# A change to a kernel

A Trainium2 kernel in raw Bass. Each change is traced through the code before it is run; then its result is given, and at the end why.

## The inputs

From the reference program:

~~~python
kernel_name = 'mk_early_fusion_d1_tok_img512_r4_ea23ac'
~~~

The reference program's inputs, by name, type and shape:

~~~text
x: float32 [32, 3, 224, 224]
txt: float32 [32, 77, 128]
L0_tok_w: float32 [128, 768]
L0_tok_b: float32 [128]
L0_attn_w_qkv: float32 [384, 128]
L0_attn_b_qkv: float32 [384]
L0_attn_w_pre: float32 [8, 8]
L0_attn_w_post: float32 [8, 8]
L0_attn_w_out: float32 [128, 128]
L0_attn_b_out: float32 [128]
L0_ffn_Wg: float32 [128, 8]
L0_ffn_W1: float32 [8, 128, 512]
L0_ffn_b1: float32 [8, 512]
L0_ffn_W2: float32 [8, 512, 128]
L0_ffn_b2: float32 [8, 128]
L0_ffn_ln_g: float32 [128]
L0_ffn_ln_b: float32 [128]
L0_ffn_out_g: float32 [128]
L0_ffn_out_b: float32 [128]
~~~

## The kernel

This version passes the check below. Parts that the changes do not touch are left out, as marked.

~~~python
import numpy as np
import concourse.bass as bass
from concourse import mybir
from contextlib import ExitStack
B, C, IMG, P16 = 32, 3, 224, 16
HP = IMG // P16
TXT, D, NH, DH = 77, 128, 8, 16
NE, FH = 8, 512
NPATCH = HP * HP
N = NPATCH + TXT
R = NPATCH // 2
NT = 3
# ... lines 13 to 24 left out
TILES = (2 * B * N + NE * 127) // 128
# ... lines 26 to 29 left out
def early_fusion_kernel(nc, x, txt, w_tok, w_qkvr, b_qkr, b_v, w_pre, w_post, w_out, b_out, w_gate,
# ... lines 31 to 36 left out
    with ctx:
        def sb(name, shape, dt=f32):
            return ctx.enter_context(nc.sbuf_tensor(name, shape, dt))
# ... lines 40 to 47 left out
        wout = sb("wout", [D, D])
        bout = sb("bout", [R, D])
        wgate = sb("wgate", [D, NE])
        w1hi = sb("w1hi", [D, NE * FH], f32r)
        w1lo = sb("w1lo", [D, NE * FH], f32r)
        b1hl = sb("b1hl", [2, NE * FH], f32r)
        w2s = sb("w2s", [128, NE * FC * D])
        b2hl = sb("b2hl", [2, NE * D], f32r)
        lng = sb("lng", [D, 1])
        lnb = sb("lnb", [D, 1])
        outg = sb("outg", [R, D])
        outb = sb("outb", [R, D])
        cosT = sb("cosT", [D, 2, NP])
        idn = sb("idn", [128, 128])
        iot = sb("iot", [R, NE])
        mhalf = sb("mhalf", [R, NT])
        epsT = sb("epsT", [R, NT])
        mone = sb("mone", [R, NT])
        one3 = sb("one3", [R, NT])
        pk = sb("pk", [2, 2])
        one2 = sb("one2", [2, 128])
        ones2 = sb("ones2", [2, 128], f32r)
        cst = sb("cst", [R, 4, NT, NE])
        trf = sb("trf", [R, 2, R])
        trb = sb("trb", [R, 2, R], bf16)
        stage = sb("stage", [128, 2, 2048])
        xt = sb("xt", [KR + 1, HP * IMG])
# ... lines 75 to 81 stand in the diff
        xn = sb("xn", [R, NT, D])
        xnT = sb("xnT", [D, NP])
        xnR = sb("xnR", [D, 128 // RK, RK])
        rc = sb("rc", [D, 2, NP])
        rsn = sb("rsn", [D, 2, NP])
        qT = sb("qT", [D, 2, NP])
        kT = sb("kT", [D, NP])
        khi = sb("khi", [D, 2, NP], f32r)
        klo = sb("klo", [D, 2, NP], f32r)
        QR = 2
        qhi = sb("qhi", [D, QR, NP], f32r)
        qlo = sb("qlo", [D, QR, NP], f32r)
        V = sb("V", [128, FULL + 1, D])
        VP = sb("VP", [128, NH, FULL, D])
        VR = sb("VR", [128, NR, D])
        nmax = sb("nmax", [R, NH * NT])
        esum = sb("esum", [R, NH * NT])
        rsum = sb("rsum", [R, NH * NT])
        E = sb("E", [R, EB, NT, NP])
        ER = sb("ER", [R, NR, NT, 128])
        AT = sb("AT", [128, 2, FULL, NP])
        ATR = sb("ATR", [128, NR, NP])
        oT = sb("oT", [D, NP])
        H1 = sb("H1", [R, NT, D])
        mv2 = sb("mv2", [R, NT, 2])
        nr2 = sb("nr2", [R, 2, NT])
        kept = sb("kept", [R, B, 2, NT])
# ... lines 109 to 114 left out
        gl = sb("gl", [R, NT, NE])
# ... lines 116 to 132 left out
        slf = sb("slf", [R, 2, NT])
# ... lines 134 to 141 left out
        tabf = sb("tabf", [1, 4, TILES])
# ... lines 143 to 172 left out
        names = """tok_weights qkv_weights small_weights w1_loaded w2_loaded b1_loaded setup_gpsimd setup_vector vp_rest
            weights_rounded bias_steps x_loaded txt_loaded kept_h norm_kept rest av_rest tok_ps xnT_ps qk_ps v_ps h0 bn1 bn2 bn3
            stats1 stats2 stats3 rstd1 rstd1_steps xn xnT_sb hb rope qk_sb k_hi k_lo q_hi q_lo vb vp scores_ps
            max exp recip probs probsT_ps probsT_sb av_ps attn_sb proj_ps h1 rstd2 rstd2_steps y2 xhat x2T_ps
            x2T_sb gate_ps gate_sb top8 logit_gap gap_exp conf_steps masks both share_steps routed_cols rank_ps pos_steps pos_read
            slots scat0 scat1 table_steps table_ready tails row0 row1 row2 row3 xT_ps xa x_hi x_lo hidden_ps
            gelu hT_ps hT_sb out_ps out_sb cols place out0 out1 out2 out3 in0 in1 in2 in3 nr3 y3 t3
            rstd3 rstd3_steps carried residual3 c3 fin st0 st1 st2 st3"""
        S = {n: sem(n) for n in names.split()}
# ... lines 182 to 188 left out
        def behind(i, g, lag, has):
            if g < lag:
                return (i - 1, g - lag + NH) if has["res"] else None
# ... lines 192 to 194 left out
        def steps(eng, step):
            def peeled(i):
                step(i, i % 2, dict(attn=i < B, emb=i < B - 1, res=1 <= i <= B, rout=i >= 2, late=i >= 3,
                                     load=i < B - 2))
            every = dict(attn=True, emb=True, res=True, rout=True, late=True, load=True)
# ... lines 200 to 206 left out
        def slots(eng, total, stages, by_expert=()):
# ... lines 208 to 241 left out
        def _(sp):
# ... lines 243 to 252 left out
            def load_txt(b):
                if below(b, 1):
                    sp.wait_ge(S["setup_gpsimd"], 1)
                else:
                    sp.wait_ge(S["xn"], b)
                    sp.wait_ge(S["hb"], b)
# ... lines 259 to 268 left out
            def step(i, par, has):
                if has["load"]:
                    load(i + 2)
                if has["res"]:
# ... lines 273 to 278 left out
            sp.wait_ge(S["table_ready"], 1)
# ... lines 280 to 292 left out
            slots(sp, TILES, [(0, load_tile)])
# ... lines 294 to 305 left out
            def store(k, p):
                sp.wait_ge(S["fin"], k + 1)
                for t in range(NT):
                    n = R if t < 2 else TXT
                    sp.dma_start(out[k, t * R:t * R + n, :], fin[p][0:n, t, :]).then_inc(S[f"st{p}"], 16)
            slots(sp, B, [(3, load_image), (0, store)])
            for u in range(UP):
                sp.wait_ge(S[f"st{u}"], 12 * B)
        @block.gpsimd
        def _(pool):
# ... lines 316 to 319 left out
            g_.memset(mhalf[:], -0.5)
# ... lines 321 to 329 left out
            def norm1(b):
# ... lines 331 to 333 left out
                g_.tensor_tensor(rs1[:], rs1[:], mhalf[:], ALU.pow).then_inc(S["rstd1"], 1)
            def hb(b, par):
                pool.wait_ge(S["h0"], b + 1)
                pool.wait_ge(S["txt_loaded"], 16 * (b + 1))
                if not below(b, 2):
                    pool.wait_ge(S["h1"], b - 1)
                g_.tensor_tensor(HB[:, par], H0[:], bout[:].unsqueeze(1).broadcast_to([R, NT, D]),
                                 ALU.add).then_inc(S["hb"], 1)
            def rope_add(b, par, n):
                pool.wait_ge(S["rope"], 4 * b + 2 * n + 2)
                if n == 0:
                    if not below(b, 2):
                        pool.wait_ge(S["q_lo"], NH * (b - 1))
                    dst = qT[:, par]
                else:
                    if not below(b, 1):
                        pool.wait_ge(S["k_hi"], b)
                        pool.wait_ge(S["k_lo"], b)
                    dst = kT[:]
                g_.tensor_tensor(dst, rc[:, n, :], rsn[:, n, :], ALU.add).then_inc(S["qk_sb"], 1)
# ... lines 354 to 367 left out
                r, at = g * RK // 128, g * RK % 128
                if at == 0 and not below(i, 1):
                    pool.wait_ge(S["probsT_ps"], AC * (i - 1) + (AC // NR) * (r + 1))
                g_.tensor_tensor(ER[:, r, :, at:at + RK], E[:, g % EB, :, FULL * 128:FULL * 128 + RK],
                                 rsum[:, NT * g:NT * g + NT].unsqueeze(2).broadcast_to([R, NT, RK]), ALU.mult
                                 ).then_inc(S["rest"], 1)
            def norm2(b):
                st = S["rstd2_steps"]
                pool.wait_ge(S["stats2"], b + 1)
                g_.tensor_tensor(tv2[:, 0], mv2[:, :, 1], epsT[:], ALU.add).then_inc(st, 1)
                pool.wait_ge(st, 6 * b + 1)
                g_.tensor_tensor(nr2[:, 0], tv2[:, 0], mhalf[:], ALU.pow).then_inc(st, 1)
                pool.wait_ge(st, 6 * b + 2)
                g_.tensor_tensor(nm2[:], mv2[:, :, 0], nr2[:, 0], ALU.mult)
                g_.tensor_tensor(tv2[:, 1], mv2[:, :, 1], nr2[:, 0], ALU.mult).then_inc(st, 1)
                pool.wait_ge(st, 6 * b + 3)
                g_.tensor_tensor(nr2[:, 1], nm2[:], mone[:], ALU.mult).then_inc(S["rstd2"], 1)
                g_.tensor_tensor(tv2[:, 2], tv2[:, 1], nr2[:, 0], ALU.mult).then_inc(st, 1)
                pool.wait_ge(st, 6 * b + 4)
                g_.tensor_tensor(tv2[:, 0], tv2[:, 2], epsT[:], ALU.add).then_inc(st, 1)
                pool.wait_ge(st, 6 * b + 5)
                g_.tensor_tensor(rr2[:], tv2[:, 0], mhalf[:], ALU.pow).then_inc(st, 1)
            def shares(j):
                st = S["share_steps"]
                pool.wait_ge(S["gap_exp"], j + 1)
                g_.tensor_tensor(ed1[:], ed[:], one3[:], ALU.add).then_inc(st, 1)
                pool.wait_ge(st, 5 * j + 1)
# ... lines 395 to 400 stand in the diff
                pool.wait_ge(st, 5 * j + 4)
                g_.tensor_tensor(cm[:].rearrange("p k t e -> p (k t) e"), mk[:].rearrange("p k t e -> p (k t) e"),
                                 cf[:].rearrange("p k t -> p (k t)").unsqueeze(2).broadcast_to([R, 2 * NT, NE]),
                                 ALU.mult)
                g_.tensor_tensor(dd[:], ms[:], tokb[:], ALU.mult).then_inc(st, 1)
            def routed_columns(j, par):
                pool.wait_ge(S["share_steps"], 5 * j + 5)
                pool.wait_ge(S["xhat"], j + 1)
                g_.tensor_tensor(xr[:, par, :, D:D + NE], cm[:, 0], cm[:, 1], ALU.add)
                g_.tensor_tensor(xr[:, par, :, D + NE:ROW], dd[:], mk[:, 1], ALU.add)
                g_.tensor_scalar(tokb[:], tokb[:], 2.0 * N, None, ALU.add).then_inc(S["routed_cols"], 1)
            def scatter(j, par, k):
                if k == 0:
                    pool.wait_ge(S["slots"], j + 1)
                    pool.wait_ge(S["xhat"], j + 1)
                    carry_wait(par)
                for t in range(NT):
                    rows = R if t < 2 else TXT
                    g_.indirect_dma_start(
                        out=routed, out_offset=bass.IndirectOffsetOnAxis(ap=slu[0:rows, par, k, t:t + 1], axis=0),
                        in_=xr[0:rows, par, t, :], in_offset=None).then_inc(S[f"scat{par}"], 16)
            norm1(0)
            hb(0, 0)
            rope_add(0, 0, 0)
            rope_add(0, 0, 1)
            vpost(0, range(4))
            vpost_rest(0, 0)
            def step(i, par, has):
                for g in range(NH):
                    head = behind(i, g, 1, has)
                    if head:
                        rest(*head)
                    if g == 1 and has["late"]:
                        scatter(i - 3, 1 - par, 1)
                    if g == 2:
                        if has["emb"]:
                            norm1(i + 1)
                        if has["attn"]:
                            vpost(i, (4, 5))
                    if g == 3 and has["attn"]:
                        vpost(i, (6, 7))
# ... lines 442 to 461 stand in the diff
            def scatter_out(t, u):
                if not below(t, UP):
                    pool.wait_ge(S["carried"], t - UP + 1)
                pool.wait_ge(S["out_sb"], t + 1)
                pool.wait_ge(S["place"], t + 1)
                carry_wait(2 + u).then_inc(S["carried"], 1)
                g_.indirect_dma_start(
                    out=results.rearrange("n (k d) -> (n k) d", k=2),
                    out_offset=bass.IndirectOffsetOnAxis(ap=du[:, u, :], axis=0), in_=OT[:, u, :], in_offset=None,
                    bounds_check=2 * B * N - 1, oob_is_err=False).then_inc(S[f"out{u}"], 16)
            slots(pool, TILES, [(0, scatter_out)])
            def residual3(k, p):
                pool.wait_ge(S["y3"], k + 1)
                g_.tensor_tensor(H3[p], H3[p], outb[:].unsqueeze(1).broadcast_to([R, NT, D]), ALU.add
                                 ).then_inc(S["residual3"], 1)
            def norm3(k, p):
                pool.wait_ge(S["stats3"], k + 1)
                g_.tensor_tensor(rs3[:, p], mv3[:, p, :, 1], epsT[:], ALU.add).then_inc(S["rstd3_steps"], 1)
                pool.wait_ge(S["rstd3_steps"], k + 1)
                g_.tensor_tensor(rs3[:, p], rs3[:, p], mhalf[:], ALU.pow).then_inc(S["rstd3"], 1)
            slots(pool, B, [(1, residual3), (0, norm3)])
        @block.scalar
        def _(act):
            for a in range(2):
                act.dma_start(stage[:, a, :], w1[:, a * 2048:(a + 1) * 2048]).then_inc(S["w1_loaded"], 16)
            for dst, src in ((w2s, w2), (pk, pick), (tio, tiota), (tailt, tail)):
                act.dma_start(dst[:], src).then_inc(S["w2_loaded"], 16)
# ... lines 489 to 556 left out
                    last = nc.scalar.activation(y2[:, t, :], H1[:, t, :], ACT.Identity, bias=nr2[:, 1, t:t + 1],
                                                scale=nr2[:, 0, t:t + 1])
                last.then_inc(S["y2"], 1)
            def xhat(j, par):
                act.wait_ge(S["y2"], j + 1)
                act.wait_ge(S["rstd2_steps"], 6 * j + 6)
                if not below(j, 2):
                    act.wait_ge(S[f"scat{par}"], 48 * (j - par))
                for t in range(NT):
                    last = nc.scalar.activation(xr[:, par, t, 0:D], y2[:, t, :], ACT.Copy, scale=rr2[:, t:t + 1])
                last.then_inc(S["xhat"], 1)
            normedT(0)
            k_hi(0, 0)
            q_hi(0, 0, 0)
            q_hi(0, 0, 1)
            def step(i, par, has):
                for g in range(NH):
                    if has["attn"]:
                        probs(i, g)
                    head = behind(i, g, 2, has)
                    if head:
                        probsT(*head)
                        if head[1] % 4 == 3:
                            restT(head[0], head[1] // 4)
                    if g == 2 and has["res"]:
                        attn_out(i - 1)
                    if g < NH - 2 and has["attn"]:
# ... lines 584 to 590 stand in the diff
                        x2_T(i - 2)
                    if g == 3 and has["emb"]:
                        normedT(i + 1)
                    if g == 5 and has["res"]:
                        normed2(i - 1)
                    if g == 6 and has["emb"]:
                        k_hi(i + 1, 1 - par)
                    if g == 7 and has["res"]:
                        xhat(i - 1, 1 - par)
            steps(act, step)
            def affine(t, u):
                act.wait_ge(S["xT_ps"], t + 1)
                if not below(t, 2):
                    act.wait_ge(S["x_lo"], t - 1)
                nc.scalar.activation(xa[:, u % 2], PS[:, u % 2, 0:D], ACT.Identity, bias=lnb[:, 0:1],
                                     scale=lng[:, 0:1]).then_inc(S["xa"], 1)
            def gelu(t, u):
                act.wait_ge(S["hidden_ps"], t + 1)
                if not below(t, 2):
                    act.wait_ge(S["hT_ps"], t - 1)
                nc.scalar.activation(hs[:, u % 2], PS[:, 2 + u % 2, :], ACT.Gelu_apprx_tanh).then_inc(S["gelu"], 1)
            def result(t, u):
                act.wait_ge(S["out_ps"], t + 1)
                act.wait_ge(S["cols"], t + 1)
                if not below(t, UP):
                    act.wait_ge(S[f"out{u}"], 4 * (t - u))
                nc.scalar.activation(OT[:, u], PS[:, 6 + u % 2, 0:D], ACT.Copy, scale=cd[:, u, 0:1]
                                     ).then_inc(S["out_sb"], 1)
            slots(act, TILES, [(2, affine), (1, gelu), (-1, result)])
# ... lines 620 to 628 left out
            slots(act, B, [(0, normed3)])
        @block.vector
        def _(dve):
# ... lines 632 to 637 left out
            dve.wait_ge(S["setup_vector"], 2)
            v.tensor_copy(ones2[:], one2[:]).then_inc(S["setup_vector"], 1)
            dve.wait_ge(S["setup_vector"], 3)
            for a in range(2):
                v.tensor_tensor(w1lo[:, a * 2048:(a + 1) * 2048], stage[:, a, :],
                                w1hi[:, a * 2048:(a + 1) * 2048].bitcast(f32),
                                ALU.subtract).then_inc(S["weights_rounded"], 1)
            dve.wait_ge(S["w2_loaded"], 64)
            tmp = VP[0:2].rearrange("p h t d -> p (h t d)")
            bs = S["bias_steps"]
            for n, (dst, src, loaded) in enumerate(((b1hl[:, 0:2048], stage[0:2, 0], 32),
                                                    (b1hl[:, 2048:4096], stage[0:2, 1], 32),
                                                    (b2hl[:], stage[0:2, 0, 0:NE * D], 48))):
                cols = dst.shape[1]
                dve.wait_ge(S["b1_loaded"], loaded)
                v.tensor_copy(dst, src).then_inc(bs, 1)
                dve.wait_ge(bs, 4 * n + 1)
                v.tensor_tensor(tmp[:, 0:cols], src, dst.bitcast(f32), ALU.subtract).then_inc(bs, 1)
                dve.wait_ge(bs, 4 * n + 2)
                v.tensor_scalar(src, dst.bitcast(f32), pk[:, 0:1], None, ALU.mult).then_inc(bs, 1)
                dve.wait_ge(bs, 4 * n + 3)
                v.scalar_tensor_tensor(dst, tmp[:, 0:cols], pk[:, 1:2], src, ALU.mult, ALU.add).then_inc(bs, 1)
            dve.wait_ge(S["small_weights"], 16 * NSMALL)
            v.tensor_copy(trb[:], trf[:])
            v.tensor_copy(base[:], cst[:, 2, 0, :]).then_inc(S["setup_vector"], 1)
            def stats(src, mv, b, bn, done):
                for t in range(NT):
# ... lines 665 to 675 stand in the diff
                else:
                    dve.wait_ge(S["hb"], b)
                v.tensor_copy(H0[:, 0:2, :], PS[0:R, MA, 0:2 * D].rearrange("p (t d) -> p t d", t=2)
                              ).then_inc(S["h0"], 1)
                dve.wait_ge(S["txt_loaded"], 16 * (b + 1))
                dve.wait_ge(S["h0"], b + 1)
                stats(H0, mv1, b, S["bn1"], S["stats1"])
            def normed(b):
                dve.wait_ge(S["rstd1"], b + 1)
                if not below(b, 1):
                    dve.wait_ge(S["xnT_ps"], b)
                for t in range(NT):
                    last = v.tensor_scalar(xn[:, t, :], H0[:, t, :], mv1[:, t, 0:1], rs1[:, t:t + 1],
                                           ALU.subtract, ALU.mult)
                last.then_inc(S["xn"], 1)
            def rope_mul(b, n):
                for m, (dst, bank) in enumerate(((rc, MA), (rsn, MB))):
                    dve.wait_ge(S["qk_ps"], 4 * b + 2 * n + m + 1)
                    if m == 0 and not below(b, 1):
                        dve.wait_ge(S["qk_sb"], 2 * b - 1 + n)
                    v.scalar_tensor_tensor(dst[:, n, :], PS[:, bank, 0:NP], bqk[:, 2 * n + m:2 * n + m + 1],
                                           cosT[:, m, :], ALU.add, ALU.mult).then_inc(S["rope"], 1)
            def values(b):
                dve.wait_ge(S["v_ps"], b + 1)
                if not below(b, 1):
                    dve.wait_ge(S["vp"], NH * b)
                    dve.wait_ge(S["vp_rest"], NR * b)
                v.tensor_tensor(V[:], PS[:, MA, 0:(FULL + 1) * D].rearrange("p (t d) -> p t d", d=D),
                                bv[:].unsqueeze(1).broadcast_to([128, FULL + 1, D]), ALU.add).then_inc(S["vb"], 1)
            def q_lo(i, par, g):
                dve.wait_ge(S["q_hi"], NH * i + g + 1)
                dve.wait_ge(S["qk_sb"], 2 * i + 1)
                v.scalar_tensor_tensor(qlo[:, g % QR, :], qT[:, par, :], wpre[:, g:g + 1],
                                       qhi[:, g % QR, :].bitcast(f32), ALU.mult, ALU.subtract).then_inc(S["q_lo"], 1)
            def k_lo(b, par):
                dve.wait_ge(S["k_hi"], b + 1)
                v.tensor_tensor(klo[:, par], kT[:], khi[:, par].bitcast(f32), ALU.subtract).then_inc(S["k_lo"], 1)
            def head_probs(i, g):
                dve.wait_ge(S["exp"], NT * (NH * i + g + 1))
                v.reciprocal(rsum[:, NT * g:NT * g + NT], esum[:, NT * g:NT * g + NT]).then_inc(S["recip"], 1)
                dve.wait_ge(S["recip"], NH * i + g + 1)
                for t in range(NT):
                    last = v.tensor_scalar(E[:, g % EB, t, 0:FULL * 128], E[:, g % EB, t, 0:FULL * 128],
                                           rsum[:, NT * g + t:NT * g + t + 1], None, ALU.mult)
                last.then_inc(S["probs"], 1)
            def head_max(i, g):
                for t in range(NT):
                    n = NT * g + t
                    dve.wait_ge(S["scores_ps"], NH * NT * i + n + 1)
                    v.tensor_reduce(nmax[:, n:n + 1], PS[0:R, t, 0:N], AX.X, ALU.max, negate=True
                                    ).then_inc(S["max"], 1)
            def residual(j, par):
                dve.wait_ge(S["proj_ps"], j + 1)
                dve.wait_ge(S["hb"], j + 1)
                if not below(j, 1):
                    dve.wait_ge(S["y2"], j)
                    dve.wait_ge(S["kept_h"], 16 * j)
                v.tensor_tensor(H1[:], PS[0:R, MB, 0:NT * D].rearrange("p (t d) -> p t d", t=NT), HB[:, par],
                                ALU.add).then_inc(S["h1"], 1)
                dve.wait_ge(S["h1"], j + 1)
                stats(H1, mv2, j, S["bn2"], S["stats2"])
            def keep(j):
# ... lines 738 to 749 stand in the diff
                dve.wait_ge(S["top8"], j + 1)
                v.tensor_tensor(dl[:], m8[:, :, 1], m8[:, :, 0], ALU.subtract).then_inc(S["logit_gap"], 1)
                for t in range(NT):
                    last = v.max_index(ix8[:, t, :], m8[:, t, :], gl[:, t, :])
                last.then_inc(S["conf_steps"], 1)
            def experts(j):
                cs = S["conf_steps"]
                dve.wait_ge(cs, 3 * j + 1)
                v.tensor_copy(ixf[:].rearrange("p k t -> p t k"), ix8[:, :, 0:2]).then_inc(cs, 1)
                dve.wait_ge(cs, 3 * j + 2)
                v.tensor_tensor(eq[:].rearrange("p k t e -> p (k t) e"),
                                iot[:].unsqueeze(1).broadcast_to([R, 2 * NT, NE]),
                                ixf[:].rearrange("p k t -> p (k t)").unsqueeze(2).broadcast_to([R, 2 * NT, NE]),
                                ALU.is_equal).then_inc(cs, 1)
                dve.wait_ge(cs, 3 * j + 3)
                v.tensor_tensor(mk[:], eq[:], cst[:, 0:2], ALU.mult).then_inc(S["masks"], 1)
            def places(j, par):
                st = S["pos_steps"]
                dve.wait_ge(S["rank_ps"], j + 1)
                dve.wait_ge(S["routed_cols"], j + 1)
                v.tensor_tensor(ps_[:], PS[0:R, MB, 0:NT * NE].rearrange("p (t e) -> p t e", t=NT),
                                base[:].unsqueeze(1).broadcast_to([R, NT, NE]), ALU.add).then_inc(st, 1)
                dve.wait_ge(st, 3 * j + 1)
                for k in range(2):
                    v.tensor_tensor(sl[:, k], mk[:, k], ps_[:], ALU.mult)
                v.tensor_tensor(base[:], PS[0:R, MB, NT * NE:(NT + 1) * NE], base[:], ALU.add
                                ).then_inc(S["pos_read"], 1)
                dve.wait_ge(S["pos_read"], j + 1)
                v.tensor_reduce(slf[:], sl[:], AX.X, ALU.add).then_inc(st, 1)
# ... lines 779 to 786 stand in the diff
            values(0)
            k_lo(0, 0)
            q_lo(0, 0, 0)
            def step(i, par, has):
                for g in range(NH):
                    if has["attn"]:
# ... lines 793 to 823 stand in the diff
            done = [0]
            def then(ins):
                done[0] += 1
                ins.then_inc(ts, 1)
                dve.wait_ge(ts, done[0])
            region = cst[0:1, 2, 0, :]
            then(v.tensor_copy(basu[:], base[0:1, :]))
            then(v.tensor_tensor(cnt[:], base[0:1, :], region, ALU.subtract))
            then(v.tensor_scalar(cni[:, 0], cnt[:], 127.0, None, ALU.add))
            then(v.tensor_scalar(cni[:, 1], cni[:, 0], 7, None, ALU.logical_shift_right))
            then(v.tensor_copy(ntl[:], cni[:, 1]))
            then(v.tensor_copy(cum[:, 0:1], ntl[:, 0:1]))
            for e in range(1, NE):
                then(v.tensor_tensor(cum[:, e:e + 1], cum[:, e - 1:e], ntl[:, e:e + 1], ALU.add))
            then(v.tensor_tensor(adr[:, 0], cum[:], ntl[:], ALU.subtract))
            then(v.tensor_scalar(adr[:, 1], adr[:, 0], -128.0, None, ALU.mult))
            then(v.tensor_tensor(adr[:, 2], adr[:, 1], region, ALU.add))
            then(v.tensor_tensor(adr[:, 0, 0:NE - 1], adr[:, 2, 1:NE], adr[:, 2, 0:NE - 1], ALU.subtract))
            L = NE - 1
            then(v.tensor_tensor(cmp_[:], tio[:, 0].unsqueeze(2).broadcast_to([1, TILES, NE]),
                                 cum[:].unsqueeze(1).broadcast_to([1, TILES, NE]), ALU.is_ge))
            then(v.tensor_tensor(cda[:, :, 0:L], cmp_[:, :, 0:L],
                                 adr[:, 0, 0:L].unsqueeze(1).broadcast_to([1, TILES, L]), ALU.mult))
            then(v.tensor_reduce(tabf[:, 0], cmp_[:, :, 0:L], AX.X, ALU.add))
            then(v.tensor_reduce(tabf[:, 1], cda[:, :, 0:L], AX.X, ALU.add))
            then(v.tensor_tensor(tabf[:, 1], tabf[:, 1], tio[:, 1], ALU.add))
            then(v.tensor_scalar(tabf[:, 2], tabf[:, 1], -1.0, float(DUMMY), ALU.mult, ALU.add))
            then(v.tensor_tensor(tabf[:, 3], tabf[:, 2], cmp_[:, :, L], ALU.mult))
# ... lines 852 to 863 stand in the diff
                dve.wait_ge(S["cols"], t + 1)
                v.tensor_copy(du[:, u, :], cd[:, u, 1:2]).then_inc(S["place"], 1)
            def split(t, u):
                dve.wait_ge(S["xa"], t + 1)
                if not below(t, 2):
                    dve.wait_ge(S["hidden_ps"], t - 1)
                v.tensor_copy(xhi[:, u % 2], xa[:, u % 2]).then_inc(S["x_hi"], 1)
                dve.wait_ge(S["x_hi"], t + 1)
                v.tensor_tensor(xlo[:, u % 2], xa[:, u % 2], xhi[:, u % 2].bitcast(f32), ALU.subtract
                                ).then_inc(S["x_lo"], 1)
            def hiddenT(t, u):
                dve.wait_ge(S["hT_ps"], t + 1)
                if not below(t, 2):
                    dve.wait_ge(S["out_ps"], t - 1)
                v.tensor_copy(GT[:, u % 2], PS[:, 4 + u % 2, :]).then_inc(S["hT_sb"], 1)
            slots(dve, TILES, [(2, split), (1, columns), (0, hiddenT)], (columns,))
            def stats_back(k, p):
                if not below(k, UP):
                    dve.wait_ge(S["y3"], k - UP + 1)
                v.tensor_copy(nr3[:, p], kept[:, bass.ds(k, 1)].rearrange("p a n t -> p (a n) t")
                              ).then_inc(S["nr3"], 1)
            def sum3(k, p):
                dve.wait_ge(S[f"in{p}"], 16 * (k - p) + 64)
                v.tensor_tensor(T3[p], RES[p][:, :, 0, :], RES[p][:, :, 1, :], ALU.add).then_inc(S["t3"], 1)
                dve.wait_ge(S["y3"], k + 1)
                dve.wait_ge(S["t3"], 2 * k + 1)
                v.tensor_tensor(T3[p], T3[p], Y3[p], ALU.add).then_inc(S["t3"], 1)
                dve.wait_ge(S["t3"], 2 * k + 2)
                stats(T3[p], mv3[:, p], k, S["bn3"], S["stats3"])
            def output(k, p):
# ... lines 894 to 900 left out
                if not below(k, UP):
                    dve.wait_ge(S[f"st{p}"], 12 * (k - p))
# ... lines 903 to 906 left out
            slots(dve, B, [(3, stats_back), (0, sum3), (-1, output)])
        @block.tensor
        def _(pe):
# ... lines 910 to 948 left out
            def scores(i, par, g):
                pe.wait_ge(S["q_lo"], NH * i + g + 1)
                if g == 0:
                    pe.wait_ge(S["k_lo"], i + 1)
# ... lines 953 to 986 left out
            def proj(j):
                pe.wait_ge(S["attn_sb"], j + 1)
                if not below(j, 1):
                    pe.wait_ge(S["gate_sb"], j)
                for t in range(NT):
                    last = mm(PS[0:R, MB, t * D:(t + 1) * D], oT[:, t * R:(t + 1) * R], wout[:], start=True, stop=True)
                last.then_inc(S["proj_ps"], 1)
# ... lines 994 to 1008 left out
            def rank(j, emb):
                pe.wait_ge(S["both"], j + 1)
                if emb:
                    pe.wait_ge(S["rope"], 4 * (j + 4))
                elif below(j, B - 1):
                    pe.wait_ge(S["h1"], j + 2)
                m_, z = msb[:].rearrange("p t e -> p (t e)"), NT * NE
                before, every = trb[:, 0, :], trb[:, 1, :]
                mm(PS[0:R, MB, 0:z], before, m_, start=True, stop=False)
                mm(PS[0:R, MB, NE:z], every, m_[:, 0:2 * NE], start=False, stop=False)
                mm(PS[0:R, MB, 2 * NE:z], every, m_[:, 0:NE], start=False, stop=False)
                for t in range(NT):
                    last = mm(PS[0:R, MB, z:z + NE], every, m_[:, t * NE:(t + 1) * NE], start=False,
                              stop=(t == NT - 1))
                last.then_inc(S["rank_ps"], 1)
            tok(0, 0)
            tok(0, 1)
            pe.wait_ge(S["small_weights"], 16 * NSMALL)
            xn_T(0)
            pe.wait_ge(S["qkv_weights"], 48)
            for n in range(2):
                for m in range(2):
                    qk(0, n, m)
            vproj(0)
            def step(i, par, has):
                emb = has["emb"]
                for g in range(NH):
                    if has["attn"]:
                        scores(i, par, g)
                    if emb:
                        if g < 2:
# ... lines 1040 to 1049 stand in the diff
                    last = behind(i, g, 3, has)
                    if last:
                        weighted(*last)
# ... lines 1053 to 1060 stand in the diff
                        weighted_rest(last[0], last[1] // 4)
                    if g == 0 and has["rout"]:
                        x2T_(i - 2, par)
                    if g == 1 and has["rout"]:
                        gate(i - 2)
            steps(pe, step)
            pe.wait_ge(S["table_ready"], 1)
            pe.wait_ge(S["attn_sb"], B)
            pe.wait_ge(S["bias_steps"], 12)
            def rowsT(t, u):
                pe.wait_ge(S[f"row{u}"], 4 * (t - u) + 16)
                if not below(t, 2):
                    pe.wait_ge(S["xa"], t - 1)
                tr(PS[:, u % 2, 0:D], XB[:, u, 0:D], idn[:]).then_inc(S["xT_ps"], 1)
            def hidden(t, u, e):
                pe.wait_ge(S["x_lo"], t + 1)
                if not below(t, 2):
                    pe.wait_ge(S["gelu"], t - 1)
                cols, o = bass.ds(e * FH, FH), PS[:, 2 + u % 2, :]
                mm(o, xhi[:, u % 2], w1hi[:, cols], start=True, stop=False)
                mm(o, xlo[:, u % 2], w1hi[:, cols], start=False, stop=False)
                mm(o, xhi[:, u % 2], w1lo[:, cols], start=False, stop=False)
                mm(o, ones2[:], b1hl[:, cols], start=False, stop=True).then_inc(S["hidden_ps"], 1)
            def hT(t, u):
                pe.wait_ge(S["gelu"], t + 1)
                if not below(t, 2):
# ... lines 1087 to 1099 left out
            slots(pe, TILES, [(2, rowsT), (1, hidden), (0, hT), (-1, second)], (hidden, second))
# ... lines 1101 to 1166 left out
~~~

## The check

Each version is built for the chip and then run in the instruction-level simulator with its race detector on. The run must end, and the outputs must be finite and agree with the reference within bounds. A version can fail by a data race, a semaphore race, a deadlock, NaN or inf, wrong values, a read of memory that it has not written, or a refusal by the build. The simulator fills memory that was never written with NaN and refuses most reads of bytes that still belong to an earlier tile.

## Change 1, to the kernel above

~~~diff
--- before.py
+++ after.py
@@ -75,7 +75,7 @@
         H0 = sb("H0", [R, NT, D])
         HB = sb("HB", [R, 2, NT, D])
         bst = sb("bst", [R, NT, 6])
-        hold = sb("hold", [R, 1])
+        hold = sb("hold", [R, 4])
         holdp = sb("holdp", [R, 2 + UP])
         mv1 = sb("mv1", [R, NT, 2])
         rs1 = sb("rs1", [R, NT])
@@ -395,6 +395,8 @@
                 g_.tensor_tensor(cf[:, 0, :], ed1[:], mone[:], ALU.pow).then_inc(st, 1)
                 pool.wait_ge(st, 5 * j + 2)
                 g_.tensor_tensor(cf[:, 1, :], ed[:], cf[:, 0, :], ALU.mult).then_inc(st, 1)
+            def both_masks(j):
+                st = S["share_steps"]
                 pool.wait_ge(S["masks"], j + 1)
                 g_.tensor_tensor(msb[:], mk[:, 0], mk[:, 1], ALU.add).then_inc(S["both"], 1)
                 g_.tensor_tensor(ms[:], mk[:, 0], mk[:, 1], ALU.add).then_inc(st, 1)
@@ -442,20 +444,23 @@
                         vpost_rest(i, 1)
                     if g == 0 and has["late"]:
                         scatter(i - 3, 1 - par, 0)
-                    if g == 4 and has["rout"]:
-                        shares(i - 2)
                     if g == 4 and has["res"]:
                         norm2(i - 1)
-                    if g == 5 and has["emb"]:
-                        rope_add(i + 1, 1 - par, 0)
-                    if g == 6 and has["emb"]:
-                        rope_add(i + 1, 1 - par, 1)
-                        hb(i + 1, 1 - par)
-                    if g == 6 and has["rout"]:
-                        routed_columns(i - 2, par)
+                    if g == 5:
+                        if has["emb"]:
+                            rope_add(i + 1, 1 - par, 0)
+                        if has["rout"]:
+                            shares(i - 2)
+                    if g == 6:
+                        if has["emb"]:
+                            rope_add(i + 1, 1 - par, 1)
+                        if has["rout"]:
+                            both_masks(i - 2)
+                            routed_columns(i - 2, par)
                     if g == 7 and has["emb"]:
                         vpost(i + 1, range(4))
                         vpost_rest(i + 1, 0)
+                        hb(i + 1, 1 - par)
             steps(pool, step)
             scatter(B - 1, 1, 0)
             scatter(B - 1, 1, 1)
@@ -584,7 +589,7 @@
                         q_hi(i, par, g + 2)
                     if g >= NH - 2 and has["emb"]:
                         q_hi(i + 1, 1 - par, g + 2 - NH)
-                    if g == 3 and has["rout"]:
+                    if g == 4 and has["rout"]:
                         act.wait_ge(S["logit_gap"], i - 1)
                         nc.scalar.activation(ed[:], dl[:], ACT.Exp).then_inc(S["gap_exp"], 1)
                     if g == 0 and has["rout"]:
@@ -665,11 +670,11 @@
                     last = v.bn_stats(bst[:, t, :], src[:, t, :])
                 last.then_inc(bn, 1)
                 dve.wait_ge(bn, b + 1)
-                v.tensor_copy(hold[:], bst[:, 0, 0:1])
+                v.tensor_copy(hold[:, 0:1], bst[:, 0, 0:1])
                 for t in range(NT):
                     last = v.bn_aggr(mv[:, t, :], bst[:, t, :])
                 last.then_inc(done, 1)
-            def tokens(b):
+            def token_stats(b):
                 dve.wait_ge(S["tok_ps"], b + 1)
                 if below(b, 1):
                     dve.wait_ge(S["setup_gpsimd"], 4)
@@ -738,12 +743,13 @@
                 dve.wait_ge(S["rstd2"], j + 1)
                 v.tensor_copy(kept[:, bass.ds(j, 1)].rearrange("p a n t -> p (a n) t"), nr2[:]
                               ).then_inc(S["norm_kept"], 1)
-            def top(j):
+            def logits(j):
                 dve.wait_ge(S["gate_ps"], j + 1)
                 v.tensor_copy(gl[:], PS[0:R, MB, 0:NT * NE].rearrange("p (t e) -> p t e", t=NT)
                               ).then_inc(S["gate_sb"], 1)
+            def top(j):
                 dve.wait_ge(S["gate_sb"], j + 1)
-                v.tensor_copy(hold[:], gl[:, 0, 0:1])
+                v.tensor_copy(hold[:, 1:2], gl[:, 0, 0:1])
                 for t in range(NT):
                     last = v.max(m8[:, t, :], gl[:, t, :])
                 last.then_inc(S["top8"], 1)
@@ -779,8 +785,8 @@
                 dve.wait_ge(st, 3 * j + 2)
                 v.tensor_copy(slu[:, par], slf[:]).then_inc(st, 1)
                 dve.wait_ge(st, 3 * j + 3)
-                v.tensor_copy(hold[:], slf[:, 0, 0:1]).then_inc(S["slots"], 1)
-            tokens(0)
+                v.tensor_copy(hold[:, 2:3], slf[:, 0, 0:1]).then_inc(S["slots"], 1)
+            token_stats(0)
             normed(0)
             rope_mul(0, 0)
             rope_mul(0, 1)
@@ -793,31 +799,33 @@
                         head_max(i, g)
                         if g < NH - 1:
                             q_lo(i, par, g + 1)
+                    if g == 7 and has["emb"]:
+                        k_lo(i + 1, 1 - par)
+                        q_lo(i + 1, 1 - par, 0)
                     head = behind(i, g, 1, has)
                     if head:
                         head_probs(*head)
-                    if g == 0 and has["rout"]:
-                        keep(i - 2)
-                    if g == 1 and has["emb"]:
-                        tokens(i + 1)
-                    if g == 2:
-                        if has["emb"]:
+                    if has["emb"]:
+                        if g == 1:
+                            token_stats(i + 1)
+                        if g == 2:
                             normed(i + 1)
-                        if has["rout"]:
-                            top(i - 2)
+                        if g in (4, 5):
+                            rope_mul(i + 1, g - 4)
+                        if g == 6:
+                            values(i + 1)
                     if g == 3 and has["res"]:
                         residual(i - 1, 1 - par)
-                    if g in (4, 5) and has["emb"]:
-                        rope_mul(i + 1, g - 4)
-                    if g == 6 and has["emb"]:
-                        values(i + 1)
-                    if g == 3 and has["rout"]:
-                        experts(i - 2)
-                    if g == 7:
-                        if has["emb"]:
-                            k_lo(i + 1, 1 - par)
-                            q_lo(i + 1, 1 - par, 0)
-                        if has["rout"]:
+                    if has["rout"]:
+                        if g == 0:
+                            keep(i - 2)
+                        if g == 2:
+                            logits(i - 2)
+                        if g == 4:
+                            top(i - 2)
+                        if g == 6:
+                            experts(i - 2)
+                        if g == 7:
                             places(i - 2, par)
             steps(dve, step)
             ts = S["table_steps"]
@@ -852,12 +860,12 @@
             then(v.tensor_tensor(tabf[:, 1], tabf[:, 1], tabf[:, 3], ALU.add))
             then(v.tensor_copy(tab[:, 0], tabf[:, 0]))
             then(v.tensor_copy(tab[:, 1], tabf[:, 1]))
-            v.tensor_copy(hold[0:1], tabf[:, 0, 0:1]).then_inc(S["table_ready"], 1)
+            v.tensor_copy(hold[0:1, 3:4], tabf[:, 0, 0:1]).then_inc(S["table_ready"], 1)
             def columns(t, u, e):
                 dve.wait_ge(S[f"row{u}"], 4 * (t - u) + 16)
                 if not below(t, UP):
                     dve.wait_ge(S[f"out{u}"], 4 * (t - u))
-                v.tensor_copy(hold[:], mhalf[:, 0:1])
+                v.tensor_copy(hold[:, 3:4], mhalf[:, 0:1])
                 v.tensor_copy(cd[:, u, :].unsqueeze(2),
                               XB[:, u, D:ROW].rearrange("p (k e) -> p k e", k=2)[:, :, bass.ds(e, 1)]
                               ).then_inc(S["cols"], 1)
@@ -1040,10 +1048,6 @@
                             tok(i + 1, g)
                         if g == 6:
                             vproj(i + 1)
-                    if g == 7 and has["rout"]:
-                        rank(i - 2, emb)
-                    if g == 3 and has["res"]:
-                        proj(i - 1)
                     head = behind(i, g, 2, has)
                     if head:
                         probs_T(*head)
@@ -1053,8 +1057,12 @@
                     if g in (4, 5) and emb:
                         qk(i + 1, g - 4, 0)
                         qk(i + 1, g - 4, 1)
+                    if g == 3 and has["res"]:
+                        proj(i - 1)
                     if g == 3 and emb:
                         xn_T(i + 1)
+                    if g == 7 and has["rout"]:
+                        rank(i - 2, emb)
                     if head and head[1] % 4 == 3:
                         rest_T(head[0], head[1] // 4)
                     if last and last[1] % 4 == 3:
~~~

### Trace

1. Diff, in order.
 - `hold` grows from [R, 1] to [R, 4], 12 bytes a partition. `stats` uses column 0, `top` 1, `places` 2, and the table end and `columns` 3.
 - Pool: `shares` is split and its tail becomes `both_masks` (`msb`, `ms`, `cm`, `dd`; semaphores `masks`, `both`, `share_steps`).
 - Pool step: `shares` moves from g=4 to g=5 after `rope_add`, `both_masks` goes to g=6, and `hb` moves from g=6 to the end of g=7.
 - Scalar: the `ed` exponential moves from g=3 to g=4.
 - Vector: `tokens` is renamed `token_stats`. `top` is split into `logits` (g=2) and `top` (g=4). `experts` moves from g=3 to g=6. `k_lo`/`q_lo` of the next image now precede `head_probs` at g=7.
 - PE: `proj` (g=3) and `rank` (g=7), both bank MB, now follow `probs_T` and `weighted`.

2. `hold` shapes. Every printed writer pairs a one-column slice with a one-column source: `hold[:, 0:1]` from `bst[:, 0, 0:1]`, `hold[:, 1:2]` from `gl[:, 0, 0:1]`, `hold[:, 2:3]` from `slf[:, 0, 0:1]`, `hold[0:1, 3:4]` from `tabf[:, 0, 0:1]`, `hold[:, 3:4]` from `mhalf[:, 0:1]`. Nothing printed reads it. Lines 894 to 906 are hidden, so a use there is not judged. The whole SBUF total cannot be formed.

3. Is `share_steps` still five a round? `ed1` gives 1, `cf[:, 0]` 2, `cf[:, 1]` 3 in `shares`; `ms` gives 4 and `dd` 5 in `both_masks`. The wait `5 * j + 4` sits after `ms`, so it covers `cf[:, 1]` and `ms` before `cm` reads `cf`. `both_masks` defines its own `st`. For j=0 the waits are 1, 2, 4, 5; for j=31 they are 156, 157, 159, 160. All are reached.

4. Does moving the exponential deadlock? Take a middle trip, i=10, j=8. Vector g=4 runs `head_max(10,4)`, `q_lo(5)`, `head_probs(3)`, `rope_mul(11,0)`, then `top(8)`. Scalar reaches the exponential at g=4 after `probs(4)`, `probsT(2)` and `q_hi(6)`.
 - `q_lo(5)` needs `q_hi(5)`, issued by Scalar at g=3; `head_probs(3)` needs the exponentials of head 3, also g=3.
 - `rope_mul(11,0)` needs PE `qk(11,0,*)` at g=4, behind `probs_T(2)` and `weighted(1)`. The transposed input comes from `normedT(11)`, Scalar g=3.
 - None needs Scalar past the new wait. `logit_gap` reaches 9 and the wait is `i - 1` = 9.

5. Pool at g=5 waits `gap_exp` 9, supplied by Scalar g=4. `rope_add(11,0)` before it waits `rope` 46, which is `rope_mul(11,0)` complete, Vector g=4. `norm2(9)` stays at g=4, so Scalar's `normed2(9)` at g=5 is not behind `shares`.

6. Pool at g=6: `rope_add(11,1)` waits `rope` 48 (Vector g=5); then `both_masks(8)` waits `masks` 9, from `experts(8)` at Vector g=6. Ahead of `experts` is `values(11)`, which waits `vp` 88 and `vp_rest` NR*11. The visible `vpost(i, (6, 7))` and `vpost_rest(i, 1)` are issued in the Pool's g=3 block, before the new wait. `v_ps` comes from `vproj` at PE g=6. No cycle.

7. Vector g=7: `k_lo(11)` needs `k_hi(11)`, Scalar g=6, which needs both `rope_add` results; these precede `both_masks` on Pool. `q_lo(11,0)` needs `q_hi(11,0)`, Scalar g=6. Does it overwrite `qlo` slot 0 too early? Its last reader is `scores(10,6)`; `head_max(10,7)` just waited for the scores of head 7, and the Trainium skill's tensor engine page says matmuls complete in program order. That closes the slot. The `klo` slot was last read by image 9, whose scores were waited for earlier by `head_max`.

8. `rank(8)` at PE g=7 waits `both` 9 (Pool g=6) and, with `emb`, `rope` 4*12 = 48, so both MB reads by `rope_mul(11,*)` are over. `places(8)` waits `rank_ps` 9 and `routed_cols` 9. At i=31, j=29: `emb` is false and `h1` 31 is required, that is `residual(30)` at g=3. At i=32, `h1` 32 comes from `residual(31)`. At i=33 no residual exists; `both` 32 lies behind `logits(31)`.

9. Part of the MB sequence in one trip: `gate` g=1, `logits` read g=2, `proj` g=3, residual read g=3, `qk` second halves g=4 and 5, `rank` g=7. `proj(9)` waits `gate_sb` 9, which is `logits(8)`. The order of writers is as before. The inner waits of `qk` and `gate` are left out, but their neighbours in MB do not change.

10. Removed cover: `proj`'s wait `attn_sb` i used to stand before `weighted(i,0)` at g=3, and now follows it. Could `weighted(i,0)` overwrite the accumulator that `attn_out(i-1)` reads? The waits of `weighted` lie in lines 953 to 986, which are left out; no missing wait can be read from the print. Likewise `rank` used to precede `probs_T(5)`, but its waits concern MB only. `proj` itself keeps its own waits.

11. Reuse of small buffers across rounds. `ed` and `dl`: `top(9)` is behind `places(8)` on Vector, which waits `routed_cols` 9, itself behind `share_steps` 45 and so behind the last read of `ed` and behind `gap_exp` 9. `mk`: `experts(9)` is also behind that wait, and only the trailing `tensor_scalar` carries `routed_cols`; it follows the two `xr` writes on Pool, in the same relation as printed before. The skill's GPSIMD page warns that cores are not in step, but each core keeps its own 16 partitions in order and the instruction completes only when all cores do. `msb`: `both_masks(9)` waits `masks` 10, behind `places(8)`'s wait on `rank_ps` 9. `gl` stays on Vector: `logits(9)` follows `experts(8)`, which waited `conf_steps` 25, after the last `max_index`.

12. Late `hb`. `hb(11)` waits `h0` 12, `txt_loaded` 16*12 and `h1` 10, all supplied by Vector g=1, SP's previous trip and Vector g=3. `vpost(11, range(4))` ahead of it needs image 10's early heads and `vb`, not `hb`. Consumers: `token_stats(12)` waits `hb` 12 in the next trip; `load_txt(12)` waits `hb` 12, so `H0` is not overwritten; `residual(11)` waits `hb` 12 at i=12. SP's load merely stalls longer, and nothing Pool needs before `hb(11)` comes from later SP work. For i=0, `hb(1)` needs `txt_loaded` 32 and skips the `h1` wait.

13. Weighing. All printed waits are supplied by earlier work, counts stay whole, and buffers remain ordered. The riskiest access is the early `weighted(i,0)` write beside `attn_out`'s read, whose guard is not visible; among visible ones it is the `qlo` write at g=7, closed by `dve.wait_ge(S["scores_ps"], NH * NT * i + n + 1)`. The forecast is a pass, with a data race as the alternative.

Verdict before the run: it passes the check (chance of passing: 79 in 100).

### Result

The version passed the check.

## Why change 1 passed

A near version failed with a data race:

~~~text
RaceCondition: Single-core race (core 0)
WRITE(hold) without proper synchronization with prior op WRITE(hold) which is DVE instruction #3468, but this WRITE is only synchronized with DVE instructions through #3467.
Prior Instruction I-5948 : DVE TensorCopy wait:S[bn2]>=32 out=[dt.float32@hold_set:[[1, 98], [1, 1]]] in=[dt.float32@bst_set:[[18, 98], [1, 1]]] 
Current Instruction I-5953 : DVE TensorCopy wait:S[gate_sb]>=31 out=[dt.float32@hold_set:[[1, 98], [1, 1]]] in=[dt.float32@gl_set:[[24, 98], [1, 1]]] 
~~~

From that version to this one:

~~~diff
--- before.py
+++ after.py
@@ -76,5 +76,5 @@
         HB = sb("HB", [R, 2, NT, D])
         bst = sb("bst", [R, NT, 6])
-        hold = sb("hold", [R, 1])
+        hold = sb("hold", [R, 4])
         holdp = sb("holdp", [R, 2 + UP])
         mv1 = sb("mv1", [R, NT, 2])
@@ -671,5 +671,5 @@
                 last.then_inc(bn, 1)
                 dve.wait_ge(bn, b + 1)
-                v.tensor_copy(hold[:], bst[:, 0, 0:1])
+                v.tensor_copy(hold[:, 0:1], bst[:, 0, 0:1])
                 for t in range(NT):
                     last = v.bn_aggr(mv[:, t, :], bst[:, t, :])
@@ -750,5 +750,5 @@
             def top(j):
                 dve.wait_ge(S["gate_sb"], j + 1)
-                v.tensor_copy(hold[:], gl[:, 0, 0:1])
+                v.tensor_copy(hold[:, 1:2], gl[:, 0, 0:1])
                 for t in range(NT):
                     last = v.max(m8[:, t, :], gl[:, t, :])
@@ -786,5 +786,5 @@
                 v.tensor_copy(slu[:, par], slf[:]).then_inc(st, 1)
                 dve.wait_ge(st, 3 * j + 3)
-                v.tensor_copy(hold[:], slf[:, 0, 0:1]).then_inc(S["slots"], 1)
+                v.tensor_copy(hold[:, 2:3], slf[:, 0, 0:1]).then_inc(S["slots"], 1)
             token_stats(0)
             normed(0)
@@ -861,10 +861,10 @@
             then(v.tensor_copy(tab[:, 0], tabf[:, 0]))
             then(v.tensor_copy(tab[:, 1], tabf[:, 1]))
-            v.tensor_copy(hold[0:1], tabf[:, 0, 0:1]).then_inc(S["table_ready"], 1)
+            v.tensor_copy(hold[0:1, 3:4], tabf[:, 0, 0:1]).then_inc(S["table_ready"], 1)
             def columns(t, u, e):
                 dve.wait_ge(S[f"row{u}"], 4 * (t - u) + 16)
                 if not below(t, UP):
                     dve.wait_ge(S[f"out{u}"], 4 * (t - u))
-                v.tensor_copy(hold[:], mhalf[:, 0:1])
+                v.tensor_copy(hold[:, 3:4], mhalf[:, 0:1])
                 v.tensor_copy(cd[:, u, :].unsqueeze(2),
                               XB[:, u, D:ROW].rearrange("p (k e) -> p k e", k=2)[:, :, bass.ds(e, 1)]
~~~

The easiest place to break was two Vector writes of `hold`, in trip i=32. `residual(31)` runs `stats` at g=3 and writes `hold`. `top(30)` follows at g=4 and writes it again. Its only wait before that write, `dve.wait_ge(S["gate_sb"], j + 1)`, is met by `logits(30)` at g=2, issued before that `stats`. It says nothing about the later write.

The near version's message names this pair: `wait:S[bn2]>=32` and `wait:S[gate_sb]>=31`. Order reached only #3467, likely the last `bn_stats`, while the prior write is #3468. By the message's rule, two writes of the same bytes on Vector need a wait or an explicit drain that covers the first.

Here the bytes differ. `stats` writes `hold[:, 0:1]` and `top` writes `hold[:, 1:2]`, with `hold` widened to `[R, 4]`. Within each of these two columns the next writer's wait covers the previous write: the following `bn` or `gate_sb` wait.

In full trips `head_probs` sits between the two and waits on its own `recip`, which likely covers the write. At i=32 `attn` is false, and `head_probs` at g=4 likely drops out; the end of `behind` is not printed.

The old kernel kept the `gl` copy inside `top`, directly before the `gate_sb` wait, so that wait covered every earlier Vector write. Splitting off `logits` and moving the rest of `top` behind `residual` removed this.

On a chip. No chip run of this version is shown, and a pass in the simulator leaves that open.

The trace in hindsight. The forecast was right, but not through the real risk. Step 2 checked only shapes and that "Nothing printed reads it"; it did not ask about write against write on `hold`, the case the near version's message reports. Step 13 named the `qlo` write and `weighted(i,0)` as the riskiest, and neither is the near version's fault. Step 4 traced a middle trip, i=10, where `head_probs(3)` hides the problem; trip i=32 was visited only for `rank`. No step that bears on the verdict is false, but some asides are inexact: for example, step 2 calls lines 894 to 906 hidden although 901 and 902 are printed, and step 10 says the waits of `rank` concern MB only although `both` guards `msb`. The recounted waits hold: 1, 2, 4, 5 and 156, 157, 159, 160 for `share_steps`, 46 and 48 for `rope`, 25 for `conf_steps`. Step 10 rested on left-out lines; the result settles that doubt for the simulator alone.

To carry over. When a routine that increments a semaphore and waits on it at once is split, list what the wait used to cover, and check scratch buffers such as `hold` for write against write in the draining trips, where other waits drop out.
